# A change to a kernel

A Trainium2 kernel in raw Bass. Each change is traced through the code before it is run; then its result is given, and at the end why.

## The inputs

From the reference program:

~~~python
kernel_name = 'mk_vit_tower_d1_tok_img4096_r4_60071d'
~~~

The reference program's inputs, by name, type and shape:

~~~text
x: float32 [16, 128, 64, 2]
L0_tok_log_dt: float32 [128]
L0_tok_B: float32 [128, 64, 2]
L0_tok_inv_A_real: float32 [128, 64]
L0_tok_A_imag: float32 [128, 64]
L0_attn_wq: float32 [4096, 1024]
L0_attn_wk: float32 [1024, 1024]
L0_attn_wv: float32 [1024, 1024]
L0_attn_wo: float32 [1024, 4096]
L0_ffn_W: float32 [1024, 1024]
L0_ffn_bias: float32 [1024]
L0_ffn_A: float32 [16, 16, 1024]
L0_ffn_Bf: float32 [16, 1024, 16]
L0_ffn_coeffs: float32 [16]
L0_ffn_scales: float32 [16]
~~~

## The kernel

This version passes the check below. Parts that the changes do not touch are left out, as marked.

~~~python
import math
from contextlib import ExitStack
import numpy as np
import concourse.bass as bass
from concourse import mybir
F32 = mybir.dt.float32
F32R = mybir.dt.float32r
I32 = mybir.dt.int32
ALU = mybir.AluOpType
ACT = mybir.ActivationFunctionType
NB, SEQ, NS = 16, 128, 64
D = 1024
A8, P = D // 128, 128
HD, NKV, GQ = 128, 8, 4
TT = 4
NT = NB * SEQ // TT
CPT = NT // SEQ
QSCALE = 1.0 / math.sqrt(HD)
EPS = 1e-5
ER = 256
NRAW, NSPLIT = 2, 4
NCHUNK, NRES = 4, 4
U_ALL = TT * NKV * CPT
H_STORES = 2 * (TT - 1)
B0, B1 = 16, 8
NTAB = B0 + B1 + A8
HBLK = 8
DVE_POS = 4
MAGIC = 12582912.0
TWO_PI_LOW = 6.283185
def s4d_and_lora_fold(nc, ins, kept, h_dram, weff_dram):
    acc, h_stored, ident = kept.acc, kept.h_stored, kept.ident
    ctx = ExitStack()
    with ctx:
        def sb(name, shape, dt=F32):
            return ctx.enter_context(nc.sbuf_tensor(name, shape, dt))
        def sem(name):
            return ctx.enter_context(nc.semaphore(name))
# ... lines 39 to 43 left out
        def big(i):
            return flat[:, i * SEQ * NTAB:(i + 1) * SEQ * NTAB].rearrange("p (s j) -> p s j", j=NTAB)
# ... lines 46 to 65 left out
        banks = [ctx.enter_context(nc.psum_tensor(f"s4d{i}", [P, 512], F32)) for i in range(8)]
# ... lines 67 to 69 left out
        dve_done = sem("dve_done")
        act_done = sem("act_done")
        lora_b_ready = sem("lora_b_ready")
        lora_ready, lora_read = sem("lora_ready"), sem("lora_read")
        lora_stored = [sem(f"lora_stored{i}") for i in range(2)]
        table_part = sem("table_part")
        w2_mul, blk_ready, blk_used, h_read = sem("w2_mul"), sem("blk_ready"), sem("blk_used"), sem("h_read")
        pool_ready = sem("pool_ready")
        NBLK = SEQ // HBLK
        marks = {}
        block = ctx.enter_context(nc.Block())
        tabs = tab[:].unsqueeze(1).broadcast_to([P, SEQ, NTAB])
        def rows(x):
            return x.unsqueeze(2).broadcast_to([P, SEQ, NTAB])
        def product(engine, n, dst, outer, inner, first, last):
            rows_o, rows_i = outer.shape[-1], inner.shape[-1]
            pos = slice(n * HBLK + first, n * HBLK + last)
            shape = [P, last - first, rows_o, rows_i]
            return engine.tensor_tensor(
                dst[:, n % 2, first:last].rearrange("p s (o i) -> p s o i", o=rows_o),
                outer[:, pos].unsqueeze(3).broadcast_to(shape),
                inner[:, pos].unsqueeze(2).broadcast_to(shape), ALU.mult)
        @block.sync
        def _(sp):
            sp.dma_start(small[:], ins["small"]).then_inc(in_small, 16)
            sp.dma_start(tab[:], ins["tab"]).then_inc(in_small, 16)
            sp.dma_start(lora_w[:], ins["lora_w"]).then_inc(in_lora, 16)
            sp.dma_start(ident[:], ins["ident"]).then_inc(in_lora, 16)
            sp.dma_start(lora_b[:], ins["lora_b"]).then_inc(in_lora, 16)
            sp.dma_start(lora_a[:], ins["lora_a"]).then_inc(in_lora, 16)
            def load_wt(n):
                a, oh = n // 2, n % 2
                sp.dma_start(lora_wt[:, n % 2, :], ins["wt"][a, :, oh * 512:(oh + 1) * 512]).then_inc(in_wt[n % 2], 16)
            load_wt(0)
            load_wt(1)
            sp.dma_start(coef[:], ins["coef"]).then_inc(in_coef, 16)
            for name, dst in (("cos", kept.cos), ("sin", kept.sin), ("mask", kept.mask),
                              ("mean_w", kept.mean_w), ("bias", kept.bias)):
                sp.dma_start(dst[:], ins[name]).then_inc(kept.in_const, 16)
            for n in range(16):
                a, oh = n // 2, n % 2
                if n + 1 < 16 and n >= 1:
                    sp.wait_ge(lora_ready, n)
                    load_wt(n + 1)
                sp.wait_ge(lora_read, n + 1)
                sp.dma_start(weff_dram[oh * 4:oh * 4 + 4, :, a, :].rearrange("t p o -> p t o"),
                             lora_out[:, n % 2, :].rearrange("p (t o) -> p t o", t=4)).then_inc(lora_stored[n % 2], 16)
            for i in range(2):
                sp.wait_ge(lora_stored[i], 16 * 8)
            for j in range(NRAW):
                sp.dma_start(kept.raw[:, j, :], ins["wqkv"][0, j]).then_inc(kept.raw_in[j], 16)
            for half in range(2):
                s = slice(half * SEQ // 2, (half + 1) * SEQ // 2)
                sp.wait_ge(h_read, (half + 1) * SEQ // 8)
                for tile in range(1, TT):
                    sp.dma_start(h_dram[tile].rearrange("p a (c s) -> p (a c) s", c=CPT)[:, :, s],
                                 hbuf[:, tile - 1].rearrange("p a (c s) -> p (a c) s", c=CPT)[:, :, s]).then_inc(h_stored, 16)
        @block.vector
        def _(dve):
            n_done = [0]
            def link(ins_):
                n_done[0] += 1
                ins_.then_inc(dve_done, 1)
                dve.wait_ge(dve_done, n_done[0])
            v = nc.vector
# ... lines 135 to 163 left out
            for k in range(2):
                ins_ = v.tensor_scalar(lora_b[:, k, :], lora_b[:, k, :], lora_w[:, k:k + 1], None, ALU.mult)
                ins_.then_inc(lora_b_ready, 1)
            link(v.tensor_tensor(turn, rows(vturn), tabs, ALU.mult))
            link(v.tensor_scalar(absturn, turn, MAGIC, None, ALU.add))
# ... lines 169 to 215 left out
            def eight(x):
                return x.unsqueeze(2).broadcast_to([P, SEQ, A8])
            rot, iot = cosr[:, :, B0 + B1:NTAB], sini[:, :, B0 + B1:NTAB]
            def scratch(x):
                return x[:, 0].rearrange("p s q -> p (s q)").rearrange("p (s a) -> p s a", a=A8)
# ... lines 221 to 236 left out
            for n in range(NBLK):
# ... lines 238 to 243 left out
                dve.wait_ge(w2_mul, n + 1)
                v.tensor_tensor(w2a[:, d], w2a[:, d], w2b[:, d], ALU.add).then_inc(blk_ready, 1)
        @block.gpsimd
        def _(pool):
            g = nc.gpsimd
            pool.wait_ge(in_small, 32)
            pool.wait_ge(dve_done, marks["decay"])
            g.tensor_tensor(mag, rows(t[:, 0, :]), tabs, ALU.mult).then_inc(table_part, 1)
            pool.wait_ge(act_done, 3)
            lower, upper = slice(0, 64), slice(64, 128)
            for i, (dst, part, table) in enumerate(((y0, lower, sini), (x0, lower, cosr),
                                                    (x0, upper, sini), (y0, upper, cosr))):
                pool.wait_ge(table_part, i + 1)
                g.tensor_tensor(dst[part], table[part, :, 0:B0], mag[part, :, 0:B0], ALU.mult).then_inc(table_part, 1)
            pool.wait_ge(in_coef, 16)
            pool.wait_ge(dve_done, marks["weights"])
            pool.wait_ge(table_part, 5)
            for n in range(NBLK):
                if n >= 2:
                    pool.wait_ge(blk_used, n - 1)
                product(g, n, pb, coef[:, 1], wb, 0, HBLK)
                product(g, n, pa, coef[:, 0], wa, DVE_POS, HBLK).then_inc(pool_ready, 1)
        @block.scalar
        def _(act):
            def lora_copies(some):
                for n in some:
                    act.wait_ge(lora_ready, n + 1)
                    if n >= 2:
                        act.wait_ge(lora_stored[n % 2], 16 * (n // 2))
                    nc.scalar.activation(lora_out[:, n % 2, :], banks[n % 2][:], ACT.Copy).then_inc(lora_read, 1)
            act.wait_ge(table_part, 1)
            nc.scalar.activation(mag, mag, ACT.Exp).then_inc(act_done, 1)
            lora_copies(range(0, 1))
            act.wait_ge(dve_done, marks["turn"])
            nc.scalar.activation(sini[:], turn, ACT.Sin, scale=-TWO_PI_LOW).then_inc(act_done, 1)
            lora_copies(range(1, 2))
            act.wait_ge(dve_done, marks["abs"])
            nc.scalar.activation(cosr[:], absturn, ACT.Sin, bias=half_pi[:], scale=-TWO_PI_LOW).then_inc(act_done, 1)
            nc.scalar.activation(t[:, 3, :], turn[:, :, 1], ACT.Sin, scale=TWO_PI_LOW / 2).then_inc(act_done, 1)
            lora_copies(range(2, 6))
            act.wait_ge(table_part, 2)
            nc.scalar.activation(y0[0:64], y0[0:64], ACT.Copy, scale=-1.0).then_inc(act_done, 1)
            lora_copies(range(6, 16))
            for n in range(SEQ // 4):
                act.wait_ge(blk_used, n // 2 + 1)
                s = slice(4 * n, 4 * n + 4)
                got = banks[2 + n % 6][:].rearrange("p (s c a) -> p s c a", s=4, a=A8)
                for tile in range(TT):
                    dst = (hbuf[:, tile - 1] if tile else acc[:]).rearrange("p a (c s) -> p s c a", c=CPT)
                    last = nc.scalar.activation(dst[:, s], got[:, :, tile * CPT:(tile + 1) * CPT], ACT.Copy)
                last.then_inc(h_read, 1)
        @block.tensor
        def _(pe):
            pe.wait_ge(in_lora, 64)
            pe.wait_ge(lora_b_ready, 2)
            for n in range(16):
                a, oh = n // 2, n % 2
                if n >= 2:
                    pe.wait_ge(lora_read, n - 1)
                for k in range(2):
                    nc.tensor.matmul(banks[n % 2][:], lora_a[:, k, a * P:(a + 1) * P],
                                     lora_b[:, k, oh * 512:(oh + 1) * 512], start=(k == 0), stop=False)
                pe.wait_ge(in_wt[n % 2], 16 * (n // 2 + 1))
                nc.tensor.matmul(banks[n % 2][:], ident[:], lora_wt[:, n % 2, :],
                                 start=False, stop=True).then_inc(lora_ready, 1)
            for n in range(NBLK):
                pe.wait_ge(blk_ready, n + 1)
                pe.wait_ge(pool_ready, n + 1)
                for half in range(2):
                    m = 2 * n + half
                    if m >= 6:
                        pe.wait_ge(h_read, m - 5)
                    for j in range(4):
                        s = half * 4 + j
                        out = banks[2 + m % 6][:, j * P:(j + 1) * P]
                        nc.tensor.matmul(out, w2a[:, n % 2, s, :], pa[:, n % 2, s, :], start=True, stop=False)
                        last = nc.tensor.matmul(out, w2a[:, n % 2, s, :], pb[:, n % 2, s, :], start=False, stop=True)
                last.then_inc(blk_used, 1)
class Step:
    def __init__(self, tile, it, q):
        self.tile_no, self.it, self.q = tile, it, q
        self.new, self.old = 1 - q, q
    def at(self, each, rest):
        value = each * (1 + self.q) + rest
        for factor, variable in ((8 * each, self.tile_no), (2 * each, self.it)):
            value = variable * factor + value
        return value
    def tile(self, j):
        return self.at(10, j - 4)
    def split_slot(self, j):
        return (10 * (1 + self.q) - 4 + j) % NSPLIT
    def raw_slot(self, j):
        return j % NRAW
    def raw_uses(self, j):
        return self.at(10 // NRAW, (j - 4) // NRAW + 1)
    def slot_free(self, j):
        return self.chunk(j - 3 if j < 10 else 8 + 2 * (j - 10) if j < 14 else j + 1)
    def chunk(self, m):
        return self.at(14, m - 8)
    def bank(self, m):
        return (14 * (1 + self.q) - 8 + m) % NCHUNK
    def unit(self, u):
        return self.at(4, u - 4)
    def heads(self):
        return self.at(1, 0)
class First(Step):
    def __init__(self):
        self.new = 0
    def tile(self, j):
        return j
    def split_slot(self, j):
        return j % NSPLIT
    def raw_uses(self, j):
        return j // NRAW + 1
    def slot_free(self, j):
        return j - 3
    def chunk(self, m):
        return m
    def bank(self, m):
        return m % NCHUNK
    def heads(self):
        return 0
LAST = Step(TT - 1, 3, 1)
LAST7 = Step(TT - 1, 3, 0)
def ffn_chunk(c):
    return (c, c) if c < 6 else (c + 8, c + 4)
def transformer(nc, ins, kept, h_dram, weff_dram, out_dram):
    acc, raw, h_stored, in_const, raw_in = kept.acc, kept.raw, kept.h_stored, kept.in_const, kept.raw_in
    cos, sin, mask, ident, mean_w, bias = kept.cos, kept.sin, kept.mask, kept.ident, kept.mean_w, kept.bias
    ctx = ExitStack()
    with ctx:
        def sb(name, shape, dt=F32):
            return ctx.enter_context(nc.sbuf_tensor(name, shape, dt))
        def sem(name):
            return ctx.enter_context(nc.semaphore(name))
        qh, ql = sb("qh", [P, 2, GQ, NT], F32R), sb("ql", [P, 2, GQ, NT], F32R)
        kh, kl = sb("kh", [P, 2, NT], F32R), sb("kl", [P, 2, NT], F32R)
        vh, vl = sb("vh", [P, 2, NT], F32R), sb("vl", [P, 2, NT], F32R)
        dev = sb("dev", [P, A8, NT])
        sq = sb("sq", [P, 2, NT])
        total, total_sq = sb("total", [P, NT]), sb("total_sq", [P, NT])
        mean = sb("mean", [P, NT])
        rstd = sb("rstd", [P, NT])
# ... lines 387 to 395 left out
        chunk_ps = [ctx.enter_context(nc.psum_tensor(f"chunk{i}", [P, NT], F32)) for i in range(NCHUNK)]
        score_ps = [ctx.enter_context(nc.psum_tensor(f"score{i}", [P, NT], F32)) for i in range(2)]
        turn_ps = ctx.enter_context(nc.psum_tensor("turn", [P, NT], F32))
        attn_ps = ctx.enter_context(nc.psum_tensor("attn", [P, NT], F32))
# ... lines 400 to 404 left out
        turn_ready, turn_free = sem("turn_ready"), sem("turn_free")
        v_hi = sem("v_hi")
        score_ready, score_free = sem("score_ready"), sem("score_free")
        max_step, max_ready, exp_ready = sem("max_step"), sem("max_ready"), sem("exp_ready")
        inv_step, prob_ready = sem("inv_step"), sem("prob_ready")
        pt_hi = sem("pt_hi")
        attn_ready, attn_free = sem("attn_ready"), sem("attn_free")
        o_hi = sem("o_hi")
        dev_in = sem("dev_in")
        acc_in = sem("acc_in")
        acc_tiles = sem("acc_tiles")
        h2_half = sem("h2_half")
        sum_step, total_ready = sem("sum_step"), sem("total_ready")
        mean_ready, mean_read = sem("mean_ready"), sem("mean_read")
        dev_ready, sq_ready, sq_read = sem("dev_ready"), sem("sq_ready"), sem("sq_read")
        var_step, var_ready, rstd_step, std_ready = sem("var_step"), sem("var_ready"), sem("rstd_step"), sem("std_ready")
        norm_ready, x_hi, x_lo = sem("norm_ready"), sem("x_hi"), sem("x_lo")
        res_in = [sem(f"res_in{i}") for i in range(NRES)]
        res_out = [sem(f"res_out{i}") for i in range(NRES)]
        q_as_x = [t_[:].rearrange("p z h s -> p (z h) s") for t_ in (qh, ql)]
        def x_of(job):
            return q_as_x if job in (5, 7) else (xh[:], xl[:])
        block = ctx.enter_context(nc.Block())
        @block.sync
        def _(sp):
            def load(st, j, src):
                sp.wait_ge(w_lo, st.tile(j) + 1)
                sp.dma_start(raw[:, j % NRAW, :], src).then_inc(raw_in[j % NRAW], 16)
            def step_loads(st, new, old):
                for j in range(6):
                    load(st, j, ins["wqkv"][new, j])
                for j in range(4):
                    load(st, 6 + j, ins["wo"][old, j])
            def tile_loads(tile):
                with sp.Fori(0, 3) as it:
                    for q in range(2):
                        step_loads(Step(tile, it, q), it * 2 + (1 + q), it * 2 + q)
                step_loads(Step(tile, 3, 0), 7, 6)
            for j in range(NRAW, 6):
                load(First(), j, ins["wqkv"][0, j])
            with sp.Fori(0, TT - 1) as tile:
                tile_loads(tile)
                step_loads(Step(tile, 3, 1), 0, 7)
            tile_loads(TT - 1)
            def tile_of(slot):
                if 6 <= slot < 10:
                    return ins["wo"][NKV - 1, slot - 6]
                c = slot if slot < 6 else slot - 4
                return weff_dram[c % A8].rearrange("p a o -> p (a o)")
            def residual(c):
                t_, o, slot = c // A8, c % A8, c % NRES
                if c >= NRES:
                    sp.wait_ge(res_out[slot], 16 * (c // NRES))
                if c % A8 == 0:
                    sp.wait_ge(h2_half, 32 * (t_ + 1))
                sp.dma_start(res[:, slot, :], h_dram[t_][:, o, :]).then_inc(res_in[slot], 16)
            def store(c):
                slot = c % NRES
                sp.wait_ge(chunk_free, LAST.chunk(ffn_chunk(c)[0]) + (NCHUNK + 1))
                sp.dma_start(out_dram[c // A8, c % A8], res[:, slot, :]).then_inc(res_out[slot], 16)
            slots = 10 + TT * A8 - 6
            for j in range(5):
                load(LAST, j, tile_of(j))
            for slot in range(slots + 1):
                if slot + 5 < slots:
                    load(LAST, slot + 5, tile_of(slot + 5))
                if slot < 6 or 10 <= slot < slots:
                    residual(slot if slot < 6 else slot - 4)
                if 1 <= slot < 7 or 10 < slot:
                    store(slot - 1 if slot < 7 else slot - 5)
            for slot in range(NRES):
                sp.wait_ge(res_out[slot], 16 * (TT * A8 // NRES))
        @block.gpsimd
        def _(pool):
            g = nc.gpsimd
            def job(n, dst):
                pool.wait_ge(dev_in, n * 16)
                for a in range(1, A8):
                    if a > 1:
                        pool.wait_ge(sum_step, n * 6 + (a - 7))
                    ins_ = g.tensor_tensor(total[:], dst[:, 0, :] if a == 1 else total[:], dst[:, a, :], ALU.add)
                    ins_.then_inc(total_ready if a == A8 - 1 else sum_step, 1)
                pool.wait_ge(mean_read, n * 1)
                for a in range(A8):
                    g.tensor_tensor(dst[:, a, :], dst[:, a, :], mean[:], ALU.subtract).then_inc(dev_ready, 1)
                for a in range(1, A8):
                    pool.wait_ge(sq_ready, n * 8 + (a + 1))
                    if a > 1:
                        pool.wait_ge(sq_read, n * 8 + (a - 8))
                    g.tensor_tensor(total_sq[:], sq[:, 0, :] if a == 1 else total_sq[:], sq[:, a % 2, :],
                                    ALU.add).then_inc(sq_read, 2 if a == 1 else 1)
                pool.wait_ge(rstd_step, n * 2 + 2)
                for a in range(A8):
                    g.tensor_tensor(dst[:, a, :], dst[:, a, :], rstd[:], ALU.mult).then_inc(norm_ready, 1)
            def load_h(n, dst, tile):
                pool.dma_start(dst[:], h_dram[tile]).then_inc(dev_in, 16)
            def store_sums(tile):
                last = Step(tile, 3, 1)
                for half in range(2):
                    pool.wait_ge(chunk_free, last.chunk(6 + 4 * (half + 1)) + NCHUNK)
                    pool.dma_start(h_dram[tile][:, 4 * half:4 * half + 4, :],
                                   acc[:, 4 * half:4 * half + 4, :]).then_inc(h2_half, 16)
            pool.wait_ge(h_stored, 16 * H_STORES)
            for tile in range(TT - 1):
                pool.wait_ge(x_lo, tile * 8 + 8)
                load_h(tile + 1, dev, tile + 1)
                job(tile + 1, dev)
                store_sums(tile)
                pool.wait_ge(h2_half, tile * 32 + 32)
                pool.dma_start(acc[:], h_dram[tile + 1]).then_inc(acc_in, 16)
                pool.wait_ge(acc_in, 16 * (tile + 1))
                pool.sem_inc(acc_tiles, 1)
            pool.wait_ge(x_lo, 8 * 4)
            load_h(4, dev, 0)
            job(4, dev)
            pool.wait_ge(x_lo, 8 * 5)
            load_h(5, dev, 1)
            job(5, dev)
            store_sums(TT - 1)
            pool.wait_ge(h2_half, 32 * TT)
            load_h(6, acc, 2)
            job(6, acc)
            pool.wait_ge(x_lo, 8 * 6)
            load_h(7, dev, 3)
            job(7, dev)
        @block.tensor
        def _(pe):
            mm = nc.tensor.matmul
            def three(out, wah, wal, bh, bl, start, stop):
                mm(out, wah, bh, start=start, stop=False)
                mm(out, wah, bl, start=False, stop=False)
                return mm(out, wal, bh, start=False, stop=stop)
            def first_norm():
                for a in range(A8):
                    last = mm(score_ps[0][:], mean_w[:], acc[:, a, :], start=(a == 0), stop=(a == A8 - 1))
                last.then_inc(mean_ready, 1)
                for a in range(A8):
                    pe.wait_ge(sq_ready, a + 1)
                    last = mm(score_ps[1][:], mean_w[:], sq[:, a % 2, :], start=(a == 0), stop=(a == A8 - 1))
                    last.then_inc(var_step, 1)
            def mean_of(n, units):
                pe.wait_ge(score_free, units + 2)
                pe.wait_ge(total_ready, n * 1)
                mm(score_ps[1][:], mean_w[:], total[:], start=True, stop=True).then_inc(mean_ready, 1)
            def variance_of(n):
                pe.wait_ge(sq_read, n * 8)
                pe.wait_ge(mean_read, n * 1)
                mm(score_ps[1][:], mean_w[:], total_sq[:], start=True, stop=True).then_inc(var_ready, 1)
            def project(st, m, j, x=None, x_count=None, midway=None):
                x = x or (xh[:], xl[:])
                pe.wait_ge(chunk_free, st.chunk(m) + 1)
                pe.wait_ge(w_lo, st.tile(j) + (NRAW + 1))
                slot = st.split_slot(j)
                for a in range(A8):
                    if midway is not None and a == A8 // 2:
                        midway()
                    if x_count is not None:
                        pe.wait_ge(x_lo, x_count + (a + 1))
                    w = slice(a * P, (a + 1) * P)
                    last = three(chunk_ps[st.bank(m)][:], wh[:, slot, w], wl[:, slot, w],
                                 x[0][:, a, :], x[1][:, a, :], a == 0, a == A8 - 1)
                last.then_inc(chunk_ready, 1)
            def turn_v(st):
                pe.wait_ge(chunk_free, st.chunk(1) + (NCHUNK + 1))
                pe.wait_ge(turn_free, st.heads() * 5 + 1)
                for u in range(CPT):
                    last = nc.tensor.transpose(turn_ps[:, u * P:(u + 1) * P], vt[:, u * P:(u + 1) * P], ident[:])
                last.then_inc(turn_ready, 1)
# ... lines 573 to 584 left out
            def turn_probs(st, u):
                pe.wait_ge(prob_ready, st.unit(u) + 1)
                pe.wait_ge(turn_free, st.heads() * 5 + (u - 3))
                for h in range(GQ):
                    last = nc.tensor.transpose(turn_ps[:, h * P:(h + 1) * P], prob[:, u % 2, h, :], ident[:])
                last.then_inc(turn_ready, 1)
            def attend(st, u):
                pe.wait_ge(turn_free, st.heads() * 5 + (u - 2))
                pe.wait_ge(attn_free, st.unit(u) + 1)
                keys = slice(u * P, (u + 1) * P)
                three(attn_ps[:], vh[:, st.old, keys], vl[:, st.old, keys],
                      pth[:], ptl[:], True, True).then_inc(attn_ready, 1)
            def wo_chunks(st, between=None):
                for o in range(A8):
                    pe.wait_ge(chunk_free, st.chunk(6 + o) + 1)
                    if o == 0:
                        pe.wait_ge(attn_free, st.unit(3) + 2)
                    slot = st.split_slot(6 + o // 2)
                    if o % 2 == 0:
                        pe.wait_ge(w_lo, st.tile(6 + o // 2) + (NRAW + 1))
                    for h in range(GQ):
                        w = slice(h * 256 + (o % 2) * P, h * 256 + (o % 2) * P + P)
                        last = three(chunk_ps[st.bank(6 + o)][:], wh[:, slot, w], wl[:, slot, w],
                                     oh[:, h, :], ol[:, h, :], h == 0, h == GQ - 1)
                    last.then_inc(chunk_ready, 1)
                    if between and o == between[0]:
                        between[1]()
            def step(st, x_count=None, job=None):
                if job is not None:
                    mean_of(job, st.unit(0))
                scores(st, 0)
                project(st, 0, 0, x_count=x_count)
                scores(st, 1, job)
                project(st, 1, 1, midway=lambda: turn_probs(st, 0))
                scores(st, 2)
                attend(st, 0)
                project(st, 2, 2, midway=lambda: turn_probs(st, 1))
                scores(st, 3)
                attend(st, 1)
                project(st, 3, 3, midway=lambda: turn_probs(st, 2))
                attend(st, 2)
                if st is LAST:
                    mean_of(5, st.unit(0) + 4)
                project(st, 4, 4, midway=lambda: turn_probs(st, 3))
                project(st, 5, 5, midway=lambda: attend(st, 3))
                if st is LAST:
                    wo_chunks(st, (7, lambda: variance_of(5)))
                    return
                turn_v(st)
                if job is not None:
                    variance_of(job)
                wo_chunks(st)
            def tile_steps(tile):
                with pe.Fori(0, 3) as it:
                    for q in range(2):
                        step(Step(tile, it, q))
                step(Step(tile, 3, 0), job=tile + 1)
            pe.wait_ge(in_const, 16 * 5)
            first_norm()
            for j in range(6):
                project(First(), j, j, x_count=0 if j == 0 else None)
            turn_v(First())
            with pe.Fori(0, TT - 1) as tile:
                tile_steps(tile)
                step(Step(tile, 3, 1), x_count=tile * 8 + 8)
            tile_steps(TT - 1)
            step(LAST, x_count=8 * 4)
            for c in range(6, TT * A8):
                t_, o = c // A8, c % A8
                if t_ in (1, 2) and o == 2:
                    mean_of(5 + t_, U_ALL)
                if t_ in (1, 2) and o == 6:
                    variance_of(5 + t_)
                project(LAST, *ffn_chunk(c), x=x_of(4 + t_), x_count=8 * (4 + t_) if o == 0 else None)
        @block.scalar
        def _(act):
            def copy(dst, src, done):
                nc.scalar.activation(dst, src, ACT.Copy).then_inc(done, 1)
            def weights(st, j):
                if not (isinstance(st, First) and j < NSPLIT):
                    act.wait_ge(chunk_ready, st.slot_free(j))
                act.wait_ge(raw_in[j % NRAW], st.raw_uses(j) * 16)
                copy(wh[:, st.split_slot(j), :], raw[:, j % NRAW, :], w_hi)
            def squares(n, src, read, some=range(A8)):
                for a in some:
                    act.wait_ge(dev_ready, n * 8 + (a + 1))
                    if a >= 2:
                        act.wait_ge(read, n * 8 + (a - 1) if read is var_step else n * 8 + (a - 9))
                    nc.scalar.activation(sq[:, a % 2, :], src[:, a, :], ACT.Square).then_inc(sq_ready, 1)
            def read_mean(n):
                act.wait_ge(mean_ready, n * 1 + 1)
                copy(mean[:], score_ps[1][:], mean_read)
            def deviation(n):
                act.wait_ge(rstd_step, n * 2 + 1)
                nc.scalar.activation(rstd[:], rstd[:], ACT.Sqrt).then_inc(std_ready, 1)
            def x_high(n, dst, src, some):
                for a in some:
                    act.wait_ge(norm_ready, n * 8 + (a + 1))
                    copy(dst[0][:, a, :], src[:, a, :], x_hi)
# ... lines 684 to 688 left out
            def rope_hi(st, j, m):
                act.wait_ge(rope_ready, st.heads() * 5 + (m + 1))
                dst = kh[:, st.new, :] if j == 0 else qh[:, st.new, j - 2, :]
                copy(dst, roped[:], r_hi)
            def v_split(st):
                act.wait_ge(turn_ready, st.heads() * 5 + 1)
                copy(vh[:, st.new, :], turn_ps[:], v_hi)
# ... lines 696 to 702 left out
            def probs_hi(st, u):
                act.wait_ge(turn_ready, st.heads() * 5 + (u - 3))
                copy(pth[:], turn_ps[:], pt_hi)
            def attn_hi(st, u):
                act.wait_ge(attn_ready, st.unit(u) + 1)
                if u == 0:
                    act.wait_ge(chunk_ready, st.chunk(0))
                copy(oh[:, :, u * SEQ:(u + 1) * SEQ], attn_ps[:].rearrange("p (h s) -> p h s", h=GQ), o_hi)
            def step(st, job=None):
                ffn = st is LAST
                def some_squares(i):
                    if job is not None:
                        squares(job, dev, sq_read, range(2 * i, 2 * i + 2))
# ... lines 716 to 757 left out
                weights(st, 9)
                if ffn:
                    squares(5, dev, sq_read, range(0, 2))
                else:
                    rope_hi(st, 5, 4)
                weights(st, 10)
                if ffn:
                    squares(5, dev, sq_read, range(2, 5))
                if job is not None:
                    deviation(job)
                    x_high(job, (xh, xl), dev, range(0, 4))
                weights(st, 11)
                if ffn:
                    squares(5, dev, sq_read, range(5, 8))
                if job is not None:
                    x_high(job, (xh, xl), dev, range(4, 8))
                weights(st, 12)
            def tile_steps(tile):
                with act.Fori(0, 3) as it:
                    for q in range(2):
                        step(Step(tile, it, q))
                step(Step(tile, 3, 0), tile + 1)
            first, second = First(), Step(0, 0, 0)
            for j in range(NRAW):
                weights(first, j)
            squares(0, dev, var_step)
            deviation(0)
            x_high(0, (xh, xl), dev, range(A8))
            weights(first, NRAW)
            act.wait_ge(h_stored, 16 * H_STORES)
            for j in range(6):
                weights(*((first, j + 3) if j < 3 else (second, j - 3)))
                if j >= 1 and j - 1 != 1:
                    m = (0, None, 1, 2, 3, 4)[j - 1]
                    rotate(first, j - 1, m)
# ... lines 793 to 796 left out
            with act.Fori(0, TT - 1) as tile:
                tile_steps(tile)
                step(Step(tile, 3, 1))
            tile_steps(TT - 1)
            step(LAST)
            for c in range(6, TT * A8):
                t_, o = c // A8, c % A8
                if c + 7 < 10 + TT * A8 - 6:
                    weights(LAST, c + 7)
                if c == 6:
                    deviation(5)
                if c == 7:
                    x_high(5, x_of(5), dev, range(A8))
                if t_ in (1, 2):
                    src = acc if t_ == 1 else dev
                    if o == 3:
                        read_mean(5 + t_)
                    if o == 4:
                        squares(5 + t_, src, sq_read)
                    if o == 6:
                        deviation(5 + t_)
                    if o == 7:
                        x_high(5 + t_, x_of(5 + t_), src, range(A8))
        @block.vector
        def _(dve):
            v = nc.vector
            def split_lo(dst, src, hi, done):
                v.tensor_tensor(dst, src, hi.bitcast(F32), ALU.subtract).then_inc(done, 1)
            def weights(st, j):
                slot = st.split_slot(j)
                dve.wait_ge(w_hi, st.tile(j) + 1)
                split_lo(wl[:, slot, :], raw[:, j % NRAW, :], wh[:, slot, :], w_lo)
            def deviation(n):
                if isinstance(n, int) and n == 0:
                    dve.wait_ge(var_step, A8)
                else:
                    dve.wait_ge(var_ready, n * 1)
                v.tensor_scalar(rstd[:], score_ps[1][:], EPS, None, ALU.add).then_inc(rstd_step, 1)
            def invert(n):
                dve.wait_ge(std_ready, n * 1 + 1)
                v.reciprocal(rstd[:], rstd[:]).then_inc(rstd_step, 1)
            def x_low(n, dst, src, some):
                for a in some:
                    dve.wait_ge(x_hi, n * 8 + (a + 1))
                    split_lo(dst[1][:, a, :], src[:, a, :], dst[0][:, a, :], x_lo)
            def first_norm():
                dve.wait_ge(mean_ready, 1)
                for a in range(A8):
                    v.tensor_tensor(dev[:, a, :], acc[:, a, :], score_ps[0][:], ALU.subtract).then_inc(dev_ready, 1)
                deviation(0)
                invert(0)
                dve.wait_ge(rstd_step, 2)
                for a in range(A8):
                    v.tensor_tensor(dev[:, a, :], dev[:, a, :], rstd[:], ALU.mult).then_inc(norm_ready, 1)
                    if a >= 1:
                        x_low(0, (xh, xl), dev, [a - 1])
                x_low(0, (xh, xl), dev, [A8 - 1])
            def rope(st, j, m):
                def seqs(x):
                    return x.rearrange("p (c s) -> p c s", c=CPT)
                def table(x):
                    return x[:].unsqueeze(1).broadcast_to([P, CPT, SEQ])
# ... lines 859 to 862 left out
                dve.wait_ge(rope_step, st.heads() * 5 + (m + 1))
                v.tensor_tensor(roped[:], direct[:], rot[:], ALU.add).then_inc(rope_ready, 1)
            def rope_lo(st, j, m):
                dve.wait_ge(r_hi, st.heads() * 5 + (m + 1))
                hi, lo = (x[:, st.new, :] if j == 0 else y[:, st.new, j - 2, :] for x, y in ((kh, qh), (kl, ql)))
                split_lo(lo, roped[:], hi, r_lo)
            def v_copy(st):
                dve.wait_ge(chunk_ready, st.chunk(1) + 1)
                v.tensor_copy(vt[:], chunk_ps[st.bank(1)][:]).then_inc(chunk_free, 1)
            def v_split(st):
                dve.wait_ge(v_hi, st.heads() + 1)
                split_lo(vl[:, st.new, :], turn_ps[:], vh[:, st.new, :], turn_free)
            def maxima(st, u):
                dve.wait_ge(score_ready, st.unit(u) + 1)
                v.tensor_tensor(prob[:, u % 2], score_ps[u % 2][:].rearrange("p (h s) -> p h s", h=GQ),
                                mask[:].unsqueeze(1).broadcast_to([P, GQ, SEQ]), ALU.add).then_inc(score_free, 1)
                dve.wait_ge(score_free, st.unit(u) + 3)
                v.reduce_max(stat[:, u % 2, 0, :], prob[:, u % 2], mybir.AxisListType.X).then_inc(max_step, 1)
                dve.wait_ge(max_step, st.unit(u) + 1)
                v.tensor_scalar(stat[:, u % 2, 0, :], stat[:, u % 2, 0, :], -QSCALE, None,
                                ALU.mult).then_inc(max_ready, 1)
            def normalise(st, u):
                dve.wait_ge(exp_ready, st.unit(u) + 1)
                v.reciprocal(stat[:, u % 2, 2, :], stat[:, u % 2, 1, :]).then_inc(inv_step, 1)
                dve.wait_ge(inv_step, st.unit(u) + 1)
                v.tensor_tensor(prob[:, u % 2], prob[:, u % 2],
                                stat[:, u % 2, 2, :].unsqueeze(2).broadcast_to([P, GQ, SEQ]),
                                ALU.mult).then_inc(prob_ready, 1)
            def probs_lo(st, u):
                dve.wait_ge(pt_hi, st.unit(u) + 1)
                split_lo(ptl[:], turn_ps[:], pth[:], turn_free)
            def attn_lo(st, u):
                dve.wait_ge(o_hi, st.unit(u) + 1)
                tok = slice(u * SEQ, (u + 1) * SEQ)
                split_lo(ol[:, :, tok], attn_ps[:].rearrange("p (h s) -> p h s", h=GQ), oh[:, :, tok], attn_free)
            def add_chunk(st, o):
                if o == 0:
                    dve.wait_ge(acc_tiles, st.tile_no * 1 + 1)
                dve.wait_ge(chunk_ready, st.chunk(6 + o) + 1)
                v.tensor_tensor(acc[:, o, :], acc[:, o, :], chunk_ps[st.bank(6 + o)][:], ALU.add).then_inc(chunk_free, 1)
            def result(c):
                m, slot = ffn_chunk(c)[0], c % NRES
                dve.wait_ge(res_in[slot], 16 * (c // NRES + 1))
                dve.wait_ge(chunk_ready, LAST.chunk(m) + 1)
                v.scalar_tensor_tensor(res[:, slot, :], chunk_ps[LAST.bank(m)][:], bias[:, c % A8:c % A8 + 1],
                                       res[:, slot, :], ALU.add, ALU.add).then_inc(chunk_free, 1)
            def step(st, job=None):
                ffn = st is LAST
# ... lines 911 to 965 left out
                for o in range(A8):
                    add_chunk(st, o)
                    if o == 1:
                        weights(st, 10)
                        if job is not None:
                            deviation(job)
                            invert(job)
                    if o == 3:
                        if job is not None:
                            x_low(job, (xh, xl), dev, range(0, 4))
                        weights(st, 11)
                    if o == 5:
                        if job is not None:
                            x_low(job, (xh, xl), dev, range(4, 8))
                        weights(st, 12)
            def tile_steps(tile):
                with dve.Fori(0, 3) as it:
                    for q in range(2):
                        step(Step(tile, it, q))
                step(Step(tile, 3, 0), tile + 1)
            for given, count in ((w_lo, NRAW), (chunk_free, NCHUNK), (turn_free, 1), (score_free, 2), (attn_free, 1),
                                 (acc_tiles, 1)):
                dve.sem_inc(given, count)
            dve.wait_ge(in_const, 16 * 5)
            first, second = First(), Step(0, 0, 0)
# ... lines 991 to 994 left out
            for j in range(6):
                weights(*((first, j + 3) if j < 3 else (second, j - 3)))
                if j == 2:
                    v_copy(first)
# ... lines 999 to 1005 left out
            with dve.Fori(0, TT - 1) as tile:
                tile_steps(tile)
                step(Step(tile, 3, 1))
            tile_steps(TT - 1)
            step(LAST)
            for c in range(6, TT * A8):
                t_, o = c // A8, c % A8
                if c + 7 < 10 + TT * A8 - 6:
                    weights(LAST, c + 7)
                if c == 6:
                    deviation(5)
                    invert(5)
                if c == 7:
                    x_low(5, x_of(5), dev, range(A8))
                if t_ in (1, 2) and o == 6:
                    deviation(5 + t_)
                    invert(5 + t_)
                if t_ in (1, 2) and o == 7:
                    x_low(5 + t_, x_of(5 + t_), acc if t_ == 1 else dev, range(A8))
                result(c)
class Kept:
    def __init__(self, nc, ctx):
        def sb(name, shape):
            return ctx.enter_context(nc.sbuf_tensor(name, shape, F32))
        def sem(name):
            return ctx.enter_context(nc.semaphore(name))
        self.acc = sb("acc", [P, A8, NT])
        self.raw = sb("raw", [P, NRAW, D])
        self.cos, self.sin = sb("cos", [P, SEQ]), sb("sin", [P, SEQ])
        self.mask, self.ident = sb("mask", [P, SEQ]), sb("ident", [P, P])
        self.mean_w = sb("mean_w", [P, P])
        self.bias = sb("bias", [P, A8])
        self.h_stored, self.in_const = sem("h_stored"), sem("in_const")
        self.raw_in = [sem(f"raw_in{i}") for i in range(NRAW)]
def program(nc, ins, out_dram, h_dram, weff_dram):
    with ExitStack() as ctx:
        kept = Kept(nc, ctx)
        s4d_and_lora_fold(nc, ins, kept, h_dram, weff_dram)
        transformer(nc, ins, kept, h_dram, weff_dram, out_dram)
# ... lines 1045 to 1060 left out
def kernel(x, L0_tok_log_dt, L0_tok_B, L0_tok_inv_A_real, L0_tok_A_imag, L0_attn_wq, L0_attn_wk, L0_attn_wv,
# ... lines 1062 to 1064 left out
    def both(y):
        return np.concatenate([np.asarray(y).T] * 2, axis=0)
# ... lines 1067 to 1088 left out
    ins = {k: nc.dram_tensor(f"in_{k}", v.shape, mybir.dt.from_np(v.dtype), kind="ExternalInput").ap()
           for k, v in arrays.items()}
    out = nc.dram_tensor("out_t", (TT, A8, P, NT), F32, kind="ExternalOutput").ap()
    h_dram = nc.dram_tensor("h_t", (TT, P, A8, NT), F32, kind="Internal").ap()
    weff = nc.dram_tensor("weff", (A8, P, A8, P), F32, kind="Internal").ap()
# ... lines 1094 to 1098 left out
~~~

## The check

Each version is built for the chip and then run in the instruction-level simulator with its race detector on. The run must end, and the outputs must be finite and agree with the reference within bounds. A version can fail by a data race, a semaphore race, a deadlock, NaN or inf, wrong values, a read of memory that it has not written, or a refusal by the build. The simulator fills memory that was never written with NaN and refuses most reads of bytes that still belong to an earlier tile. The race detector takes semaphore waits and drains, with what follows from them, as order. Queue order serves between TensorE's matmuls and transposes, except in the row-tile case below; on another engine it does not order a compute instruction's write after an earlier compute instruction's read, whatever the distance. It also counts as data races, when nothing orders them, two engines on one PSUM bank and 32-partition quadrant, reads included; two matmuls from different row tiles of one tiling mode into one bank and quadrant; and two Pool instructions in which different Q7 cores both read or both write the same 16 partitions, the cores being counted from each operand's start partition. A wait on an engine's compute instruction covers its earlier compute instructions. Most reads of SBUF or PSUM bytes last written under another tensor's name are refused, padding included.

## Change 1, to the kernel above

~~~diff
--- before.py
+++ after.py
@@ -25,6 +25,7 @@
 B0, B1 = 16, 8
 NTAB = B0 + B1 + A8
 HBLK = 8
+LORA_FIRST = 13
 DVE_POS = 4
 MAGIC = 12582912.0
 TWO_PI_LOW = 6.283185
@@ -76,6 +77,7 @@
         w2_mul, blk_ready, blk_used, h_read = sem("w2_mul"), sem("blk_ready"), sem("blk_used"), sem("h_read")
         pool_ready = sem("pool_ready")
         NBLK = SEQ // HBLK
+        lora_after = {3 * i: LORA_FIRST + i for i in range(16 - LORA_FIRST)}
         marks = {}
         block = ctx.enter_context(nc.Block())
         tabs = tab[:].unsqueeze(1).broadcast_to([P, SEQ, NTAB])
@@ -283,7 +285,7 @@
             lora_copies(range(2, 6))
             act.wait_ge(table_part, 2)
             nc.scalar.activation(y0[0:64], y0[0:64], ACT.Copy, scale=-1.0).then_inc(act_done, 1)
-            lora_copies(range(6, 16))
+            lora_copies(range(6, LORA_FIRST))
             for n in range(SEQ // 4):
                 act.wait_ge(blk_used, n // 2 + 1)
                 s = slice(4 * n, 4 * n + 4)
@@ -292,11 +294,13 @@
                     dst = (hbuf[:, tile - 1] if tile else acc[:]).rearrange("p a (c s) -> p s c a", c=CPT)
                     last = nc.scalar.activation(dst[:, s], got[:, :, tile * CPT:(tile + 1) * CPT], ACT.Copy)
                 last.then_inc(h_read, 1)
+                if n % 2 == 1 and n // 2 in lora_after:
+                    lora_copies([lora_after[n // 2]])
         @block.tensor
         def _(pe):
             pe.wait_ge(in_lora, 64)
             pe.wait_ge(lora_b_ready, 2)
-            for n in range(16):
+            def lora_tile(n):
                 a, oh = n // 2, n % 2
                 if n >= 2:
                     pe.wait_ge(lora_read, n - 1)
@@ -306,6 +310,8 @@
                 pe.wait_ge(in_wt[n % 2], 16 * (n // 2 + 1))
                 nc.tensor.matmul(banks[n % 2][:], ident[:], lora_wt[:, n % 2, :],
                                  start=False, stop=True).then_inc(lora_ready, 1)
+            for n in range(LORA_FIRST):
+                lora_tile(n)
             for n in range(NBLK):
                 pe.wait_ge(blk_ready, n + 1)
                 pe.wait_ge(pool_ready, n + 1)
@@ -319,6 +325,8 @@
                         nc.tensor.matmul(out, w2a[:, n % 2, s, :], pa[:, n % 2, s, :], start=True, stop=False)
                         last = nc.tensor.matmul(out, w2a[:, n % 2, s, :], pb[:, n % 2, s, :], start=False, stop=True)
                 last.then_inc(blk_used, 1)
+                if n in lora_after:
+                    lora_tile(lora_after[n])
 class Step:
     def __init__(self, tile, it, q):
         self.tile_no, self.it, self.q = tile, it, q
@@ -367,6 +375,8 @@
 LAST7 = Step(TT - 1, 3, 0)
 def ffn_chunk(c):
     return (c, c) if c < 6 else (c + 8, c + 4)
+def mean_at(job):
+    return 10 + 8 * (job - 6)
 def transformer(nc, ins, kept, h_dram, weff_dram, out_dram):
     acc, raw, h_stored, in_const, raw_in = kept.acc, kept.raw, kept.h_stored, kept.in_const, kept.raw_in
     cos, sin, mask, ident, mean_w, bias = kept.cos, kept.sin, kept.mask, kept.ident, kept.mean_w, kept.bias
@@ -424,6 +434,20 @@
         q_as_x = [t_[:].rearrange("p z h s -> p (z h) s") for t_ in (qh, ql)]
         def x_of(job):
             return q_as_x if job in (5, 7) else (xh[:], xl[:])
+        def sums(engine, waits, n, dst):
+            waits.wait_ge(dev_in, n * 16)
+            for a in range(1, A8):
+                if a > 1:
+                    waits.wait_ge(sum_step, n * 6 + (a - 7))
+                ins_ = engine.tensor_tensor(total[:], dst[:, 0, :] if a == 1 else total[:], dst[:, a, :], ALU.add)
+                ins_.then_inc(total_ready if a == A8 - 1 else sum_step, 1)
+        def square_sums(engine, waits, n, some=range(1, A8)):
+            for a in some:
+                waits.wait_ge(sq_ready, n * 8 + (a + 1))
+                if a > 1:
+                    waits.wait_ge(sq_read, n * 8 + (a - 8))
+                engine.tensor_tensor(total_sq[:], sq[:, 0, :] if a == 1 else total_sq[:], sq[:, a % 2, :],
+                                     ALU.add).then_inc(sq_read, 2 if a == 1 else 1)
         block = ctx.enter_context(nc.Block())
         @block.sync
         def _(sp):
@@ -477,27 +501,21 @@
         @block.gpsimd
         def _(pool):
             g = nc.gpsimd
-            def job(n, dst):
-                pool.wait_ge(dev_in, n * 16)
-                for a in range(1, A8):
-                    if a > 1:
-                        pool.wait_ge(sum_step, n * 6 + (a - 7))
-                    ins_ = g.tensor_tensor(total[:], dst[:, 0, :] if a == 1 else total[:], dst[:, a, :], ALU.add)
-                    ins_.then_inc(total_ready if a == A8 - 1 else sum_step, 1)
+            def centre(n, dst):
                 pool.wait_ge(mean_read, n * 1)
                 for a in range(A8):
                     g.tensor_tensor(dst[:, a, :], dst[:, a, :], mean[:], ALU.subtract).then_inc(dev_ready, 1)
-                for a in range(1, A8):
-                    pool.wait_ge(sq_ready, n * 8 + (a + 1))
-                    if a > 1:
-                        pool.wait_ge(sq_read, n * 8 + (a - 8))
-                    g.tensor_tensor(total_sq[:], sq[:, 0, :] if a == 1 else total_sq[:], sq[:, a % 2, :],
-                                    ALU.add).then_inc(sq_read, 2 if a == 1 else 1)
+            def normalise(n, dst, some=range(A8)):
                 pool.wait_ge(rstd_step, n * 2 + 2)
-                for a in range(A8):
+                for a in some:
                     g.tensor_tensor(dst[:, a, :], dst[:, a, :], rstd[:], ALU.mult).then_inc(norm_ready, 1)
+            def job(n, dst):
+                sums(g, pool, n, dst)
+                centre(n, dst)
+                square_sums(g, pool, n)
+                normalise(n, dst)
             def load_h(n, dst, tile):
-                pool.dma_start(dst[:], h_dram[tile]).then_inc(dev_in, 16)
+                pool.dma_start(dst, h_dram[tile]).then_inc(dev_in, 16)
             def store_sums(tile):
                 last = Step(tile, 3, 1)
                 for half in range(2):
@@ -507,7 +525,7 @@
             pool.wait_ge(h_stored, 16 * H_STORES)
             for tile in range(TT - 1):
                 pool.wait_ge(x_lo, tile * 8 + 8)
-                load_h(tile + 1, dev, tile + 1)
+                load_h(tile + 1, dev[:], tile + 1)
                 job(tile + 1, dev)
                 store_sums(tile)
                 pool.wait_ge(h2_half, tile * 32 + 32)
@@ -515,18 +533,24 @@
                 pool.wait_ge(acc_in, 16 * (tile + 1))
                 pool.sem_inc(acc_tiles, 1)
             pool.wait_ge(x_lo, 8 * 4)
-            load_h(4, dev, 0)
+            load_h(4, dev[:], 0)
             job(4, dev)
             pool.wait_ge(x_lo, 8 * 5)
-            load_h(5, dev, 1)
-            job(5, dev)
+            load_h(5, dev[:], 1)
+            job_5_stored = 5
+            sums(g, pool, 5, dev)
+            centre(5, dev)
+            square_sums(g, pool, 5)
             store_sums(TT - 1)
+            normalise(5, dev, range(job_5_stored))
             pool.wait_ge(h2_half, 32 * TT)
-            load_h(6, acc, 2)
-            job(6, acc)
+            load_h(6, acc[:], 2)
+            normalise(5, dev, range(job_5_stored, A8))
             pool.wait_ge(x_lo, 8 * 6)
-            load_h(7, dev, 3)
-            job(7, dev)
+            load_h(7, dev[:], 3)
+            for n, dst in ((6, acc), (7, dev)):
+                centre(n, dst)
+                normalise(n, dst)
         @block.tensor
         def _(pe):
             mm = nc.tensor.matmul
@@ -628,7 +652,7 @@
                 project(st, 4, 4, midway=lambda: turn_probs(st, 3))
                 project(st, 5, 5, midway=lambda: attend(st, 3))
                 if st is LAST:
-                    wo_chunks(st, (7, lambda: variance_of(5)))
+                    wo_chunks(st, (6, lambda: variance_of(5)))
                     return
                 turn_v(st)
                 if job is not None:
@@ -651,11 +675,14 @@
             step(LAST, x_count=8 * 4)
             for c in range(6, TT * A8):
                 t_, o = c // A8, c % A8
-                if t_ in (1, 2) and o == 2:
-                    mean_of(5 + t_, U_ALL)
-                if t_ in (1, 2) and o == 6:
-                    variance_of(5 + t_)
-                project(LAST, *ffn_chunk(c), x=x_of(4 + t_), x_count=8 * (4 + t_) if o == 0 else None)
+                midway = None
+                for n in (6, 7):
+                    if c == mean_at(n):
+                        midway = lambda n=n: mean_of(n, U_ALL)
+                    if c == mean_at(n) + 3:
+                        midway = lambda n=n: variance_of(n)
+                project(LAST, *ffn_chunk(c), x=x_of(4 + t_), x_count=8 * (4 + t_) if o == 0 else None,
+                        midway=midway)
         @block.scalar
         def _(act):
             def copy(dst, src, done):
@@ -771,6 +798,8 @@
                     squares(5, dev, sq_read, range(5, 8))
                 if job is not None:
                     x_high(job, (xh, xl), dev, range(4, 8))
+                if ffn:
+                    deviation(5)
                 weights(st, 12)
             def tile_steps(tile):
                 with act.Fori(0, 3) as it:
@@ -803,20 +832,18 @@
                 t_, o = c // A8, c % A8
                 if c + 7 < 10 + TT * A8 - 6:
                     weights(LAST, c + 7)
-                if c == 6:
-                    deviation(5)
-                if c == 7:
-                    x_high(5, x_of(5), dev, range(A8))
-                if t_ in (1, 2):
-                    src = acc if t_ == 1 else dev
-                    if o == 3:
-                        read_mean(5 + t_)
-                    if o == 4:
-                        squares(5 + t_, src, sq_read)
-                    if o == 6:
-                        deviation(5 + t_)
-                    if o == 7:
-                        x_high(5 + t_, x_of(5 + t_), src, range(A8))
+                if c in (6, 7):
+                    x_high(5, x_of(5), dev, range(4 * (c - 6), 4 * (c - 5)))
+                for n, src in ((6, acc), (7, dev)):
+                    stage = c - mean_at(n)
+                    if stage == 0:
+                        read_mean(n)
+                    if stage in (1, 2):
+                        squares(n, src, sq_read, range(4 * (stage - 1), 4 * stage))
+                    if stage == 3:
+                        deviation(n)
+                    if stage in (4, 5):
+                        x_high(n, x_of(n), src, range(0, 2) if stage == 4 else range(2, 8))
         @block.vector
         def _(dve):
             v = nc.vector
@@ -978,6 +1005,9 @@
                         if job is not None:
                             x_low(job, (xh, xl), dev, range(4, 8))
                         weights(st, 12)
+                    if ffn and o == 6:
+                        deviation(5)
+                        invert(5)
             def tile_steps(tile):
                 with dve.Fori(0, 3) as it:
                     for q in range(2):
@@ -1012,16 +1042,19 @@
                 t_, o = c // A8, c % A8
                 if c + 7 < 10 + TT * A8 - 6:
                     weights(LAST, c + 7)
-                if c == 6:
-                    deviation(5)
-                    invert(5)
-                if c == 7:
-                    x_low(5, x_of(5), dev, range(A8))
-                if t_ in (1, 2) and o == 6:
-                    deviation(5 + t_)
-                    invert(5 + t_)
-                if t_ in (1, 2) and o == 7:
-                    x_low(5 + t_, x_of(5 + t_), acc if t_ == 1 else dev, range(A8))
+                if c in (6, 7):
+                    x_low(5, x_of(5), dev, range(4 * (c - 6), 4 * (c - 5)))
+                for n, src in ((6, acc), (7, dev)):
+                    stage = c - mean_at(n)
+                    if stage == 0:
+                        sums(v, dve, n, src)
+                    if stage in (1, 2):
+                        square_sums(v, dve, n, range(1, 4) if stage == 1 else range(4, 8))
+                    if stage == 3:
+                        deviation(n)
+                        invert(n)
+                    if stage in (4, 5):
+                        x_low(n, x_of(n), src, range(0, 2) if stage == 4 else range(2, 8))
                 result(c)
 class Kept:
     def __init__(self, nc, ctx):
~~~

### Trace

1. The hunks in order.
 - `LORA_FIRST = 13`. `lora_after` is {0: 13, 3: 14, 6: 15}.
 - ACT: `lora_copies` is cut to 6..12, and the rest follow odd `n`. These touch `banks[0..1]`, `lora_out`, `lora_read`, `lora_stored`.
 - PE: `lora_tile` runs 0..12, then 13, 14, 15 after blocks 0, 3, 6.
 - `mean_at`: job 6 gives 10, job 7 gives 18.
 - `sums` and `square_sums` take an engine. They touch `total`, `total_sq`, `sum_step`, `total_ready`, `sq_read`.
 - Pool: `job` is split. Jobs 6 and 7 keep only `centre` and `normalise`. The load of job 7 is now issued before `centre(6)`. `load_h` gets an AP.
 - PE: `variance_of(5)` moves from after chunk o=7 to after o=6. The means and variances of jobs 6 and 7 move to midway in c=10, 13, 18, 21.
 - ACT: `deviation(5)` moves into `step(LAST)`, before `weights(st, 12)`. Stages for jobs 6 and 7.
 - DVE: `deviation(5); invert(5)` move to `ffn and o == 6`. Stages with `sums` and `square_sums`.

2. LoRA interleave: can PE and ACT block each other? PE runs lora 0..12, block 0, lora 13, blocks 1..3, lora 14, blocks 4..6, lora 15. Lora 13 waits `lora_read` 12, given by the copy of tile 11, before any h copy. ACT runs h copies n=0 and 1 (`blk_used` 1), then copy 13 (`lora_ready` 14), which PE gives right after block 0. Block 3 has m=6 and 7, waiting `h_read` 1 and 2; ACT gave both before copy 13. Lora 14 waits `lora_read` 13 (copy 12), and lora 15 waits 14 (copy 13). ACT reaches copy 14 after n=7, needing `blk_used` 4, and copy 15 after n=13, needing 7. Each is given before the PE tile in question. No cycle.

3. Does SP hold anything in that phase? Its loop ends on `lora_read` 16, after h copy n=13. Copy 15 waits `lora_stored[1] >= 112`, the seven earlier odd stores, which SP issues after `lora_read` 14 at the latest. `h_read` waits come after, and nothing on PE, ACT or DVE waits for the h stores inside this phase. Banks 0 and 1 are apart from `banks[2 + m % 6]`. Whether `hbuf` or block buffers share bytes with the LoRA buffers lies in left-out lines 46 to 65.

4. Now job 5 in `step(LAST)`. ACT's printed tail for ffn is: `weights(st, 9)`, squares 0..1, `weights(st, 10)`, squares 2..4, `weights(st, 11)`, squares 5..7, `deviation(5)`, `weights(st, 12)`. `deviation(5)` opens with `act.wait_ge(rstd_step, n * 2 + 1)`, which is 11.

5. Who gives `rstd_step` 11? DVE `deviation` gives one and `invert` one. Job 0 gives 2, and jobs 1 to 4 give 8 through `tile_steps`, so 10 stand. The eleventh is DVE's `deviation(5)`. The printed DVE tail is the loop over o: o=1 `weights(st, 10)`, o=3 `weights(st, 11)`, o=5 `weights(st, 12)`, o=6 `deviation(5); invert(5)`. So DVE passes `weights(LAST, 12)` before it can give 11.

6. What does DVE's `weights(LAST, 12)` wait for? `dve.wait_ge(w_hi, st.tile(j) + 1)`. `tile(12)` is `at(10, 8)` with tile 3, it 3, q 1: 20 + 8 + 80·3 + 20·3 = 328, so it waits for 329. Is the 329th increment really ACT's copy for this same slot? The numbering starts with First j=0..5 and Step(0,0,0) j=0..2, nine copies. That step's j=3 has tile = 10 + 3 - 4 = 9, wait 10, the tenth copy. Its j=12 has tile 18, wait 19. Ten per step then follow, so 329 is exactly ACT's `weights(LAST, 12)`. The copies up to j=11 leave 328.

7. Is the circle closed? ACT stands at `rstd_step >= 11` before issuing the 329th `w_hi` copy. DVE stands at `w_hi >= 329` at o=5 before the eleventh `rstd_step`. Each engine runs its own stream in order, so neither can pass. For comparison, ordinary jobs have ACT `deviation(job)` between weights 10 and 11, and DVE `deviation(job)` at o=1 after weights 10 and before weights 11 at o=3; those orders match. In the old code `deviation(5)` came at c=6 after `weights(LAST, 13)` on both engines, which matched too. The new pair does not: ACT has it before weights 12, DVE after.

8. Could a left-out line break it? Lines 911 to 965 and 716 to 757 precede both printed tails in `step`. The diff adds nothing there, and an extra `rstd_step` there would also upset the counts of jobs 1 to 4. The circle does not depend on timing.

9. PE moves. `variance_of(5)` after o=6 waits `sq_read` 40 and `mean_read`, fed by ACT squares 5..7 and Pool, all before ACT's stall. PE reaches o=6 on its own: `w_lo` for tile(9) is available. PE is thus not the blocker; it later runs dry of `w_lo` and `chunk_free`.

10. Pool loads 6 and 7 share `dev_in`. `load_h(6, acc[:], 2)` is followed by `normalise(5, ...)`, a wait on `x_lo` 48, and `load_h(7, dev[:], 3)`. Does anything await load 6 before load 7 is issued? `x_lo` 48 comes from `x_low(5)` at c=6 and 7, while the `dev_in >= 96` wait sits in DVE's `sums` at c=10. So both DMAs may be in flight, and 96 can be met by a mixture of their increments. The Trainium skill's page "DMA: Bandwidth & Descriptors" warns of exactly that for two DMAs on one semaphore. This is a second fault, a semaphore race, but it lies behind step 7's point.

11. Are the new DVE operands legal? `total`, `acc`, `dev`, `sq` and `total_sq` are full 128-partition SBUF tensors, both inputs at partition 0, so the quadrants agree. For job 6, `sum_step` waits 36 + a - 7, i.e. 31 at a=2, against 30 from jobs 1 to 5 plus one. These counts agree.

12. Weighing. The circle between ACT's `deviation(5)` and DVE's `weights(st, 12)` in `step(LAST)` arises on every schedule. The `dev_in` mixture would be met only at c=10, after `step(LAST)`, which is never finished. The forecast is a hang in the last transformer step.

Verdict before the run: it deadlocks (chance of passing: 3 in 100).

### Result

The version deadlocked.

~~~text
DeadlockException: Deadlock detected!
simulate(): machine quiescent with 16 timeline(s) still parked — deadlock:
  core 0 I-10359: parked on SemWait { wait: SyncWait { sync_type: semaphore, id: 122, ant_name: Some("w_hi"), wait_mode: sem_ge_imm, wait_value: Some(329), wait_reg: None }, receive_overhead_ns: 7 }
  core 0 I-1708: parked on SemWait { wait: SyncWait { sync_type: semaphore, id: 123, ant_name: Some("w_lo"), wait_mode: sem_ge_imm, wait_value: Some(331), wait_reg: None }, receive_overhead_ns: 0 }
  core 0 I-2153: parked on SemWait { wait: SyncWait { sync_type: semaphore, id: 125, ant_name: Some("chunk_free"), wait_mode: sem_ge_imm, wait_value: Some(458), wait_reg: None }, receive_overhead_ns: 8 }
  core 0 I-6148: parked on SemWait { wait: SyncWait { sync_type: semaphore, id: 125, ant_name: Some("chunk_free"), wait_mode: sem_ge_imm, wait_value: Some(457), wait_reg: None }, receive_overhead_ns: 12 }
[cut]
~~~

## Trying a fix

Step 7 found it: `w_hi` 329, on which I-10359 is parked, is DVE's wait in `weights(LAST, 12)`; ACT withholds that copy at `rstd_step` 11. The message is cut before ACT's line. ACT must copy first. Step 10's `dev_in` mixture needs load 6 complete before load 7.

~~~diff
--- before.py
+++ after.py
@@ -548,4 +548,5 @@
             normalise(5, dev, range(job_5_stored, A8))
             pool.wait_ge(x_lo, 8 * 6)
+            pool.wait_ge(dev_in, 16 * 6)
             load_h(7, dev[:], 3)
             for n, dst in ((6, acc), (7, dev)):
@@ -799,7 +800,7 @@
                 if job is not None:
                     x_high(job, (xh, xl), dev, range(4, 8))
+                weights(st, 12)
                 if ffn:
                     deviation(5)
-                weights(st, 12)
             def tile_steps(tile):
                 with act.Fori(0, 3) as it:
~~~

ACT's copy 329 needs only chunks through `o` = 5, so DVE passes, adds chunk 6 and gives `rstd_step` 11; ACT then answers `invert(5)`. Pool's new wait asks only for load 6, already issued, and puts load 7's increments after the counted 96. Counts of jobs 6 and 7 agree on all engines. The remaining risk is a LoRA buffer that likely shares bytes in left-out lines, which the hang may have hidden. Chance of passing: 80 in 100.

The patched version passed the check.

The run confirms that both circle and hang are gone; it was not made on a chip. The patch cures: the reorder keeps every move, while Pool's added wait, untested alone, gives up the overlap of loads 6 and 7. A separate semaphore for load 7 would keep it, so "needs load 6 complete before load 7" is too strong. "ACT must copy first" is too strong: DVE could instead split slot 12 after `invert(5)`. "needs only chunks" omits `raw_in`. The LoRA risk was a guess at left-out lines.

## Why change 1 failed

The rule comes from the code: each engine meets its waits in stream order, so a semaphore cycle among engines never opens. Before the change both had `deviation(5)` at c=6, after `weights(LAST, 13)`. Likewise `job(6, acc)` waited for its load before the next was issued, so no uncounted `dev_in` increment could come early. A chip would hang too: the Trainium skill's page "Debugging Trainium Hangs" names unsatisfiable semaphore waits as a cause of hangs.

The trace in hindsight. The forecast was right, by the real cause. Steps 4 to 7 decided it.

Step 9 holds in "it later runs dry of `w_lo` and `chunk_free`": both fall short at c=8. PE's c=6 and c=7 need `w_lo` 329 and 330, and 330 is given. PE stops at c=8 on `chunk_free` 457, before its own `w_lo` wait for 331; the printed `w_lo` 331 fits SP's `load(LAST, 14, ...)`.

Step 8 rests on left-out lines. Its claim that an extra `rstd_step` "would also upset the counts of jobs 1 to 4" fails for one given only under `ffn`. The results settle that doubt.

Step 10's mixture was not reached in the failing run. By the code it is a real race: load 7's increments were ordered neither after DVE's wait nor after the increments it counted. The patched version orders them after load 6's, so no run shows the fault itself. Step 3 leaves buffer placement open on unseen lines; the patched version's pass found no fault there.

To carry over. When a change moves a handshake such as `deviation` into another place on two engines, list its order against every other handshake that links the two engines, directly or through a third, here `weights`, and check that the streams meet them in a compatible order.
